# A change to a kernel

A Trainium2 kernel in raw Bass for eight cores. Each change is traced through the code before it is run; then its result is given, and at the end why.

## The inputs

From the reference program:

~~~python
kernel_name = 'mk_seq_postln_d1_jaxref_4096_8fc910'
def setup_inputs(seed: int = 0):
    np.random.seed(seed)
    _w = jnp.asarray
    def _L0_attn_setup():
        import jax, jax.numpy as jnp
        import numpy as np
        import math
        D_MODEL = 2048
        D_STATE = 16
        EXPAND = 2
        D_INNER = D_MODEL * EXPAND
        DT_RANK = math.ceil(D_MODEL / 16)
        BATCH, SEQ_LEN = (2, 512)
        key = jax.random.key(seed)
        ks = jax.random.split(key, 6)
        x = jax.random.normal(ks[0], (BATCH, SEQ_LEN, D_INNER), dtype=jnp.float32)
        A_log = jnp.log(jax.random.uniform(ks[1], (D_INNER, D_STATE), minval=0.5, maxval=16.0, dtype=jnp.float32))
        D = jnp.ones((D_INNER,), dtype=jnp.float32)
        x_proj_w = 0.02 * jax.random.normal(ks[2], (DT_RANK + 2 * D_STATE, D_INNER), dtype=jnp.float32)
        dt_init_std = DT_RANK ** (-0.5)
        dt_proj_w = jax.random.uniform(ks[3], (D_INNER, DT_RANK), minval=-dt_init_std, maxval=dt_init_std, dtype=jnp.float32)
        dt = jnp.exp(jax.random.uniform(ks[4], (D_INNER,), dtype=jnp.float32) * (math.log(0.1) - math.log(0.001)) + math.log(0.001))
        dt = jnp.clip(dt, 0.0001, None)
        dt_proj_b = dt + jnp.log(-jnp.expm1(-dt))
        return {'x': x, 'A_log': A_log, 'D': D, 'x_proj_w': x_proj_w, 'dt_proj_w': dt_proj_w, 'dt_proj_b': dt_proj_b}
    _L0_attn_in = _L0_attn_setup()
    def _L0_ffn_setup():
        import jax, jax.numpy as jnp
        import numpy as np
        QMAX = 127.0
        key = jax.random.key(seed)
        k1, k2 = jax.random.split(key)
        input_act = jax.random.normal(k1, (4, 2048, 4096), dtype=jnp.float32)
        weight = jax.random.normal(k2, (4096, 4096), dtype=jnp.float32) * 0.02
        return {'input_act': input_act, 'weight': weight}
    _L0_ffn_in = _L0_ffn_setup()
    _d = {
        "L0_attn_x": _L0_attn_in["x"],
        "L0_attn_A_log": _L0_attn_in["A_log"],
        "L0_attn_D": _L0_attn_in["D"],
        "L0_attn_x_proj_w": _L0_attn_in["x_proj_w"],
        "L0_attn_dt_proj_w": _L0_attn_in["dt_proj_w"],
        "L0_attn_dt_proj_b": _L0_attn_in["dt_proj_b"],
        "L0_ffn_weight": _L0_ffn_in["weight"],
    }
    _x0 = _d["L0_attn_x"]
    _d["L0_attn_x"] = jax.random.normal(jax.random.fold_in(jax.random.key(seed), 1), (4, 2048, 4096), dtype=_x0.dtype)
    del _x0
    return _d
~~~

## The kernel

This version passes the check below. Parts that the changes do not touch are left out, as marked.

~~~python
from contextlib import ExitStack
import numpy as np
import concourse.bass as bass
import concourse.mybir as mybir
from concourse.bass_utils import run_bass_kernel_spmd
F32 = mybir.dt.float32
BF16 = mybir.dt.bfloat16
F16 = mybir.dt.float16
AF = mybir.ActivationFunctionType
OP = mybir.AluOpType
AX = mybir.AxisListType
MAGIC = 1536.0
EPS = 1e-5
def _build(D, P, L, N, R):
    assert D == 4096 and P == 1024 and L == 1024 and N == 16 and R == 128
    T = P + L
    NT = D // 128
    G = NT * N
    NC8 = L // 128
    XP = R + 2 * N
    NB = D // 128
    NJ = D // 512
    nc = bass.Bass("TRN2", target_bir_lowering=False)
    def dram_in(name, shape, dt=F32):
        return nc.dram_tensor(name, shape, dt, kind="ExternalInput").ap()
    xT = dram_in("xT", [D, T])
# ... lines 27 to 34 left out
    identh_in = dram_in("identh", [128, 128], F16)
    identf_in = dram_in("identf", [128, 128])
    out_hbm = nc.dram_tensor("out", [L, D], F32, kind="ExternalOutput").ap()
    yT_hbm = nc.dram_tensor("yT_st", [L, D], BF16).ap()
    d_hbm = nc.dram_tensor("d_st", [L, D], F32).ap()
    r_hbm = nc.dram_tensor("r_st", [L, D], F32).ap()
    es = ExitStack()
    with es:
        def sem(name):
            return es.enter_context(nc.semaphore(name))
        l_small, l_xw, l_dw = sem("l_small"), sem("l_xw"), sem("l_dw")
        l_x = [sem(f"l_x{k}") for k in range(4)]
        l_w = [sem(f"l_w{k}") for k in range(5)]
        l_h = [sem(f"l_h{k}") for k in range(6)]
        l_u = sem("l_u")
        l_xt = [sem(f"l_xt{k}") for k in range(2)]
        l_yst = [sem(f"l_yst{k}") for k in range(2)]
        l_xe = [sem(f"l_xe{k}") for k in range(2)]
        l_ye = sem("l_ye")
# ... lines 54 to 57 left out
        l_rl = [sem(f"l_rl{k}") for k in range(4)]
        l_out = [sem(f"l_out{k}") for k in range(4)]
        p_xproj, p_bt = sem("p_xproj"), sem("p_bt")
        p_dtp, p_c, p_O, p_y = sem("p_dtp"), sem("p_c"), sem("p_O"), sem("p_y")
        p_T, p_F, p_w = sem("p_T"), sem("p_F"), sem("p_w")
        v_xw, v_xc, v_A, v_bc, v_dtin = sem("v_xw"), sem("v_xc"), sem("v_A"), sem("v_bc"), sem("v_dtin")
        v_BT, v_dg, v_dD = sem("v_BT"), sem("v_dg"), sem("v_dD")
        v_R, v_c, v_O = sem("v_R"), sem("v_c"), sem("v_O")
        v_z, v_nm, v_am, v_qs = sem("v_z"), sem("v_nm"), sem("v_am"), sem("v_qs")
        v_wam, v_wqs, v_ev = sem("v_wam"), sem("v_wqs"), sem("v_ev")
        v_tiny = sem("v_tiny")
# ... lines 69 to 71 left out
        a_exp, a_ln = sem("a_exp"), sem("a_ln")
        a_E, a_dA, a_y = sem("a_E"), sem("a_dA"), sem("a_y")
        a_ssq, a_rs, a_q = sem("a_ssq"), sem("a_rs"), sem("a_q")
        a_wr = sem("a_wr")
        a_wq, a_ev, a_sq, a_fr = sem("a_wq"), sem("a_ev"), sem("a_sq"), sem("a_fr")
        g_dw, g_up, g_uo, g_x, g_w = sem("g_dw"), sem("g_up"), sem("g_uo"), sem("g_x"), sem("g_w")
        g_d, g_eps = sem("g_d"), sem("g_eps")
        def sb(stack, name, cols, dt=F32, parts=128):
            return stack.enter_context(nc.sbuf_tensor(name, [parts, cols], dt))
        def pst(stack, name, cols, dt=F32):
            return stack.enter_context(nc.psum_tensor(name, [128, cols], dt))
        identb = sb(es, "identb_sb", 128, BF16)
# ... lines 84 to 115 left out
        ps_bc = pst(esX, "ps_bc", T)
        esX.close()
        esD = ExitStack()
        bcS = sb(esD, "bcS", T, BF16, 32)
        BT = sb(esD, "BT", 2 * NC8 * 32, BF16)
        diagB = sb(esD, "diagB", N * NC8 * 128, BF16)
        diagC = sb(esD, "diagC", N * NC8 * 128, BF16)
        ones = sb(esD, "ones", P, BF16)
        xt = [sb(esD, f"xt{k}", T) for k in range(2)]
        ebuf = sb(esD, "ebuf", 1024)
        dts = [sb(esD, f"dts{k}", T) for k in range(3)]
        tot = [sb(esD, f"tot{k}", 1) for k in range(2)]
        up = [sb(esD, f"up{k}", P, BF16) for k in range(2)]
        uo = sb(esD, "uo", L, BF16)
        uT = [sb(esD, f"uT{k}", L, BF16) for k in range(2)]
        x16 = [sb(esD, f"x16{k}", L, BF16) for k in range(2)]
        dD = [sb(esD, f"dD{k}", 128, BF16) for k in range(2)]
        Er = [sb(esD, f"Er{k}", P, BF16) for k in range(3)]
        wr = [sb(esD, f"wr{k}", P, BF16) for k in range(5)]
        wT = [sb(esD, f"wT{k}", P, BF16) for k in range(5)]
        dAr = [sb(esD, f"dAr{k}", L, BF16) for k in range(3)]
        hr = [sb(esD, f"hr{k}", L, BF16) for k in range(6)]
        hT = [sb(esD, f"hT{k}", L, BF16) for k in range(6)]
        carry = sb(esD, "carry", 2 * N)
        yT16 = [sb(esD, f"yT16{k}", L, BF16) for k in range(2)]
        ps_O = [pst(esD, f"ps_O{k}", L) for k in range(2)]
        ps_y = pst(esD, "ps_y", L)
        ps_dt = pst(esD, "ps_dt", 512)
        ps_c = pst(esD, "ps_c", 512)
# ... lines 145 to 161 left out
        rl = [Wn[k][:] for k in range(2)]
        rl += [slab[0][:, k * 2 * D : (k + 1) * 2 * D].bitcast(F32) for k in range(2)]
        PL = N + 5
        y_at, c_at = {}, {}
        for p in range(PL - 3, G):
            c_at.setdefault(p - PL + 3 + (p % N == 0), []).append(p)
        for k in range(G):
            y_at.setdefault(k - k % N + max(k % N + 3, 5 + (k % N) // 2), []).append(k)
        def sE(tt):
            return 2 * tt if tt < 4 else tt + 4
        def sW(b):
            return 2 * b + 1 if b < 4 else b + 8
        def kE(tt, grp):
            return 4 * sE(tt) + grp
        def kW(b, grp):
            return 4 * sW(b) + grp
        blk = es.enter_context(nc.Block())
        @blk.sync
        def _(sp):
# ... lines 181 to 187 left out
            for i in range(NT):
                k = i % 4
                if i >= 4:
                    if i % 2 == 0:
                        sp.wait_ge(v_xc, (i - 4) // 2 + 1)
                    else:
                        sp.wait_ge(a_xc, (i - 4) // 2 + 1)
                sp.dma_start(out=xld[k][:], in_=xT[i * 128 : (i + 1) * 128, :]).then_inc(l_x[k], 16)
                if i == 3:
                    sp.dma_start(out=dwf[:], in_=dtw_in[:]).then_inc(l_dw, 16)
            sp.wait_ge(p_xproj, NT)
            sp.wait_ge(g_dw, 1)
            for i in range(2):
                sp.dma_start(out=xt[i][:], in_=xT[i * 128 : (i + 1) * 128, :]).then_inc(l_xt[i], 16)
            def by_piece(t):
                return t[:].rearrange("p (c d) -> p c d", d=128)
            def turn_u(i):
                sp.wait_ge(g_uo, i + 1)
                if i >= 2:
                    sp.wait_ge(p_O, N * (i - 1))
                sp.dma_start(out=by_piece(uT[i % 2]), in_=uo[:], transpose=True).then_inc(l_u, 16)
            def turn_w(p):
                sp.wait_ge(g_w, p + 1)
                if p >= 5:
                    sp.wait_ge(p_c, p - 4)
                sp.dma_start(out=by_piece(wT[p % 5]), in_=wr[p % 5][:], transpose=True).then_inc(l_w[p % 5], 16)
            def turn_h(g):
                sp.wait_ge(v_O, g + 1)
                if g >= 6:
                    sp.wait_ge(p_y, g - 5)
                sp.dma_start(out=by_piece(hT[g % 6]), in_=hr[g % 6][:], transpose=True).then_inc(l_h[g % 6], 16)
            def store_y(i):
                sp.wait_ge(a_y, i + 1)
                sp.dma_start(
                    out=bass.AP(yT_hbm.tensor, i * 128, [[D, 128], [128 * D, NC8], [1, 128]]),
                    in_=yT16[i % 2][:],
                ).then_inc(l_yst[i % 2], 16)
            turn_u(0)
            for p in range(PL):
                turn_w(p)
            sp.wait_ge(g_x, 1)
            sp.dma_start(out=xt[0][:], in_=xT[2 * 128 : 3 * 128, :]).then_inc(l_xt[0], 16)
            for g in range(G):
                i, n = divmod(g, N)
                if g + PL < G:
                    turn_w(g + PL)
                turn_h(g)
                if n == 6 and i >= 1:
                    store_y(i - 1)
                if n == 8 and i + 1 < NT:
                    turn_u(i + 1)
                if n == 9 and i + 3 < NT:
                    sp.wait_ge(g_x, i + 2)
                    sp.dma_start(out=xt[(i + 3) % 2][:],
                                 in_=xT[(i + 3) * 128 : (i + 4) * 128, :]).then_inc(l_xt[(i + 3) % 2], 16)
            store_y(NT - 1)
            sp.wait_ge(a_y, NT)
            def load_x(tt):
                if tt >= 2:
                    sp.wait_ge(l_dst[tt % 2], 16 * (tt // 2))
                    sp.wait_ge(a_q, tt - 1)
                sp.dma_start(out=xe[tt % 2], in_=x_own[tt * 128 : (tt + 1) * 128, :]).then_inc(l_xe[tt % 2], 16)
            def load_y(tt):
                if tt >= 1:
                    sp.wait_ge(v_z, tt)
                sp.dma_start(out=ye[:], in_=yT_hbm[tt * 128 : (tt + 1) * 128, :]).then_inc(l_ye, 16)
# ... lines 254 to 281 left out
        def _(pe):
# ... lines 283 to 302 left out
            def dt_proj(i, c):
                if i == 0 and c == 0:
                    pe.wait_ge(v_dtin, 1)
                    pe.wait_ge(a_dtin, 1)
                    pe.wait_ge(g_dw, 1)
                if 4 * i + c > 0:
                    pe.wait_ge(a_exp, 4 * i + c)
                pe.matmul(ps_dt[:], dtw16[:, i * 128 : (i + 1) * 128], dtin[:, c * 512 : (c + 1) * 512],
                          start=True, stop=True).then_inc(p_dtp, 1)
            def last_state(p):
                i, n = divmod(p, N)
                if p == 0:
                    pe.wait_ge(v_BT, 1)
                if n == 0 and i >= 1:
                    pe.wait_ge(v_c, i)
                pe.wait_ge(l_w[p % 5], 16 * (p // 5 + 1))
                o = (i % 2) * N + n
                for c in range(NC8):
                    mm = pe.matmul(ps_c[:, o : o + 1], wT[p % 5][:, c * 128 : (c + 1) * 128],
                                   BT[:, c * 32 + n : c * 32 + n + 1], start=(c == 0), stop=(c == NC8 - 1))
                mm.then_inc(p_c, 1)
            def scan_input(g):
                i, n = divmod(g, N)
                if n == 0:
                    pe.wait_ge(l_u, 16 * (i + 1))
                if i == 0:
                    pe.wait_ge(v_dg, 2 * n + 1)
                if g >= 2:
                    pe.wait_ge(v_O, g - 1)
                for c in range(NC8):
                    o = (n * NC8 + c) * 128
                    mm = pe.matmul(ps_O[g % 2][:, c * 128 : (c + 1) * 128], uT[i % 2][:, c * 128 : (c + 1) * 128],
                                   diagB[:, o : o + 128], start=True, stop=True)
                mm.then_inc(p_O, 1)
            def sum_states(g):
                i, n = divmod(g, N)
                if n == 0:
                    if i >= 1:
                        pe.wait_ge(a_y, i)
                    pe.wait_ge(g_x, i + 1)
                    pe.wait_ge(v_dD, i + 1)
                    for c in range(NC8):
                        pe.matmul(ps_y[:, c * 128 : (c + 1) * 128], x16[i % 2][:, c * 128 : (c + 1) * 128],
                                  dD[i % 2][:], start=(c % 4 == 0), stop=False)
                if i == 0:
                    pe.wait_ge(v_dg, 2 * n + 2)
                pe.wait_ge(l_h[g % 6], 16 * (g // 6 + 1))
                for c in range(NC8):
                    o = (n * NC8 + c) * 128
                    mm = pe.matmul(ps_y[:, c * 128 : (c + 1) * 128], diagC[:, o : o + 128],
                                   hT[g % 6][:, c * 128 : (c + 1) * 128], start=False,
                                   stop=(n == N - 1 and c % 4 == 3))
                mm.then_inc(p_y, 1)
            for c in range(4):
                dt_proj(0, c)
            for c in range(4):
                dt_proj(1, c)
            for p in range(PL - 3):
                last_state(p)
            scan_input(0)
            for g in range(G + 3):
                i, n = divmod(g, N)
                if g + 1 < G:
                    scan_input(g + 1)
                for p in c_at.get(g, []):
                    last_state(p)
                for k in y_at.get(g, []):
                    sum_states(k)
                if i + 2 < NT and n in (0, 1, 4, 5):
                    dt_proj(i + 2, (0, 1, 4, 5).index(n))
            pe.wait_ge(a_y, NT)
            def free_T(k):
                if k >= 2:
                    if k % 2 == 0:
                        pe.wait_ge(v_ev, k // 2)
                    else:
                        pe.wait_ge(a_ev, k // 2)
# ... lines 380 to 449 left out
        def _(act):
# ... lines 451 to 461 left out
            def exp_dt(i, c):
                act.wait_ge(p_dtp, 4 * i + c + 1)
                if c % 2 == 0 and 2 * i + c // 2 > 0:
                    act.wait_ge(a_ln, 2 * i + c // 2)
                act.activation(ebuf[:, (c % 2) * 512 : (c % 2 + 1) * 512], ps_dt[:], AF.Exp,
                               bias=dtb[:, i : i + 1]).then_inc(a_exp, 1)
            def ln_dt(i, half):
                act.wait_ge(a_exp, 4 * i + 2 * half + 2)
                if half == 0:
                    if i >= 2:
                        act.wait_ge(v_R, i - 1)
                    if i >= 3:
                        act.wait_ge(a_E, N * (i - 2))
                    act.activation(dts[i % 3][:, 0:P], ebuf[:], AF.Ln, bias=1.0,
                                   accum_out=tot[i % 2][:]).then_inc(a_ln, 1)
                else:
                    if i >= 3:
                        act.wait_ge(a_dA, N * (i - 2))
                        act.wait_ge(g_uo, i - 2)
                    act.activation(dts[i % 3][:, P:T], ebuf[:], AF.Ln, bias=1.0).then_inc(a_ln, 1)
            def prepare(i):
                exp_dt(i, 0)
                exp_dt(i, 1)
                ln_dt(i, 0)
                exp_dt(i, 2)
                exp_dt(i, 3)
                ln_dt(i, 1)
            def decay_prefix(p):
                i, n = divmod(p, N)
                if n == 0:
                    act.wait_ge(v_R, i + 1)
                if p >= 3:
                    act.wait_ge(g_w, p - 2)
                act.activation(Er[p % 3][:], dts[i % 3][:, 0:P], AF.Exp,
                               scale=A_sb[:, p : p + 1]).then_inc(a_E, 1)
            def decay_own(g):
                i, n = divmod(g, N)
                if n == 0:
                    act.wait_ge(a_ln, 2 * i + 2)
                if g >= 3:
                    act.wait_ge(v_O, g - 2)
                act.activation(dAr[g % 3][:], dts[i % 3][:, P:T], AF.Exp,
                               scale=A_sb[:, g : g + 1]).then_inc(a_dA, 1)
            def evac_y(i):
                act.wait_ge(p_y, N * (i + 1))
                if i >= 2:
                    act.wait_ge(l_yst[i % 2], 16 * (i // 2))
                act.activation(yT16[i % 2][:], ps_y[:], AF.Copy).then_inc(a_y, 1)
            act.wait_ge(v_dtin, 1)
            act.wait_ge(g_dw, 1)
            act.wait_ge(v_A, 1)
# ... lines 513 to 547 left out
            def quant_x(tt):
                act.wait_ge(v_qs, tt + 1)
                act.activation(qb[sE(tt) % 2][:], xe[tt % 2], AF.Copy, scale=dqs[:, tt : tt + 1],
                               bias=MAGIC).then_inc(a_q, 1)
# ... lines 552 to 561 left out
            def evac_q(tt, grp):
                k = kE(tt, grp)
                act.wait_ge(p_T, k + 1)
                dst = bass.AP(xqT, grp * 8 * L + tt * 128, [[NT * L, 128], [L, 8], [1, 128]])
                act.activation(dst, ps_T[k % 2][:].rearrange("p (a b) -> p a b", b=128), AF.Copy,
                               bias=-MAGIC).then_inc(a_ev, 1)
# ... lines 568 to 576 left out
            def scale_rows(jg):
                act.wait_ge(p_w, jg + 1)
                if jg >= 2:
                    act.wait_ge(v_fo, NC8 * (jg - 1))
                act.activation(wscR[jg % 2][:], ps_W[:], AF.Copy).then_inc(a_wr, 1)
# ... lines 582 to 588 left out
            def final_scale(tt):
                f = tt * 8
                act.wait_ge(v_var, tt + 1)
                act.activation(fst[:, f + 4 : f + 5], fst[:, f + 3 : f + 4], AF.Ln, bias=eps_sb[:]).then_inc(a_fr, 1)
                act.wait_ge(a_fr, 2 * tt + 1)
                act.activation(fst[:, f + 5 : f + 6], fst[:, f + 4 : f + 5], AF.Exp, scale=-0.5).then_inc(a_fr, 1)
            def store_out(tt):
                act.wait_ge(v_n, tt + 1)
                act.dma_start(out=out_hbm[tt * 128 : (tt + 1) * 128, :], in_=rl[tt % 4]).then_inc(l_out[tt % 4], 16)
# ... lines 598 to 641 left out
        def _(v):
            tiny = [0]
            def step(ins):
                ins.then_inc(v_tiny, 1)
                tiny[0] += 1
                v.wait_ge(v_tiny, tiny[0])
# ... lines 648 to 656 left out
            v.wait_ge(p_xproj, NT)
            v.wait_ge(g_dw, 1)
            v.wait_ge(a_A, 1)
            v.tensor_copy(bcS[:], ps_bc[0:32, :]).then_inc(v_bc, 1)
            v.tensor_copy(dtin[:, 1024:T], ps_dtin[:, 1024:T]).then_inc(v_dtin, 1)
            v.wait_ge(p_bt, 1)
            v.memset(ones[:], 1.0)
            v.tensor_copy(BT[:], ps_c[:].bitcast(BF16)[:, 0:512]).then_inc(v_BT, 1)
            def reverse_sum(i):
                v.wait_ge(a_ln, 2 * i + 1)
                v.wait_ge(g_up, i + 1)
                nc.vector.tensor_tensor_scan(dts[i % 3][:, 0:P], ones[:], dts[i % 3][:, 0:P], tot[i % 2][:],
                                             OP.mult, OP.subtract).then_inc(v_R, 1)
            def diagonals(n):
                eye = bass.AP(identb, 0, [[128, 128], [0, NC8], [1, 128]])
                for k, dst in ((n, diagB), (N + n, diagC)):
                    col = bass.AP(BT, NC8 * 32 + k, [[2 * NC8 * 32, 128], [32, NC8], [0, 128]])
                    v.tensor_tensor(dst[:, n * L : (n + 1) * L].rearrange("p (c t) -> p c t", t=128), eye, col,
                                    OP.mult).then_inc(v_dg, 1)
            def diag_D(i):
                if i >= 2:
                    v.wait_ge(p_y, N * (i - 2) + 1)
                v.tensor_scalar_mul(dD[i % 2][:], identb[:], dvec[:, i : i + 1]).then_inc(v_dD, 1)
            def take_carry(i):
                v.wait_ge(p_c, N * (i + 1))
                if i >= 2:
                    v.wait_ge(v_O, N * (i - 1))
                o = (i % 2) * N
                v.tensor_copy(carry[:, o : o + N], ps_c[:, o : o + N]).then_inc(v_c, 1)
            def scan(g):
                i, n = divmod(g, N)
                v.wait_ge(a_dA, g + 1)
                v.wait_ge(p_O, g + 1)
                if g >= 6:
                    v.wait_ge(l_h[g % 6], 16 * (g // 6))
                if n == 0:
                    v.wait_ge(v_c, i + 1)
                o = g % (2 * N)
                nc.vector.tensor_tensor_scan(hr[g % 6][:], dAr[g % 3][:], ps_O[g % 2][:], carry[:, o : o + 1],
                                             OP.mult, OP.add).then_inc(v_O, 1)
            v.wait_ge(v_BT, 1)
            reverse_sum(0)
            for n in range(12):
                diagonals(n)
            reverse_sum(1)
            for n in range(12, N):
                diagonals(n)
            diag_D(0)
            take_carry(0)
            for g in range(G):
                i, n = divmod(g, N)
                scan(g)
                if n == 8 and i + 2 < NT:
                    reverse_sum(i + 2)
                if n == 10 and i + 1 < NT:
# ... lines 712 to 728 left out
            def act_scale(tt):
                v.wait_ge(a_rs, 2 * tt + 2)
                nc.vector.scalar_tensor_tensor(asc[:, tt : tt + 1], damax[:, tt : tt + 1], 1.0 / 127.0,
                                               drstd[:, tt : tt + 1], OP.mult, OP.mult).then_inc(v_asc, 1)
# ... lines 733 to 740 left out
            def evac_q(tt, grp):
                k = kE(tt, grp)
                v.wait_ge(p_T, k + 1)
                dst = bass.AP(xqT, grp * 8 * L + tt * 128, [[NT * L, 128], [L, 8], [1, 128]])
                v.tensor_scalar_add(dst, ps_T[k % 2][:].rearrange("p (a b) -> p a b", b=128),
                                    -MAGIC).then_inc(v_ev, 1)
# ... lines 747 to 842 left out
        def _(g_):
            g_.memset(eps_sb[:], EPS).then_inc(g_eps, 1)
            g_.wait_ge(l_dw, 16)
            g_.tensor_copy(dtw16[:], dwf[:]).then_inc(g_dw, 1)
            def prefix_u(i):
                g_.wait_ge(a_ln, 2 * i + 1)
                g_.wait_ge(l_xt[i % 2], 16 * (i // 2 + 1))
                if i >= 2:
                    g_.wait_ge(g_w, N * (i - 1))
                g_.tensor_tensor(up[i % 2][:], dts[i % 3][:, 0:P], xt[i % 2][:, 0:P], OP.mult).then_inc(g_up, 1)
            def own_u(i):
                g_.wait_ge(a_ln, 2 * i + 2)
                if i >= 1:
                    g_.wait_ge(l_u, 16 * i)
                g_.tensor_tensor(uo[:], dts[i % 3][:, P:T], xt[i % 2][:, P:T], OP.mult).then_inc(g_uo, 1)
            def cast_x(i):
                if i >= 2:
                    g_.wait_ge(p_y, N * (i - 2) + 1)
                g_.tensor_copy(x16[i % 2][:], xt[i % 2][:, P:T]).then_inc(g_x, 1)
            def weigh(p):
                i, n = divmod(p, N)
                g_.wait_ge(a_E, p + 1)
                if n == 0:
                    g_.wait_ge(g_up, i + 1)
                if p >= 5:
                    g_.wait_ge(l_w[p % 5], 16 * (p // 5))
                g_.tensor_tensor(wr[p % 5][:], Er[p % 3][:], up[i % 2][:], OP.mult).then_inc(g_w, 1)
            prefix_u(0)
            own_u(0)
            for p in range(5):
                weigh(p)
            prefix_u(1)
            cast_x(0)
            for p in range(5, PL):
                weigh(p)
            for g in range(G):
                i, n = divmod(g, N)
                if g + PL < G:
                    weigh(g + PL)
                if n == 4 and i + 2 < NT:
                    prefix_u(i + 2)
# ... lines 884 to 887 left out
            def centre(tt):
                g_.wait_ge(v_nm, tt + 1)
                g_.tensor_scalar(xe[tt % 2], xe[tt % 2], 1.0, nmean[:, tt : tt + 1], OP.mult, OP.add).then_inc(g_d, 1)
                g_.wait_ge(g_d, tt + 1)
                g_.dma_start(out=d_hbm[tt * 128 : (tt + 1) * 128, :], in_=xe[tt % 2]).then_inc(l_dst[tt % 2], 16)
# ... lines 893 to 903 left out
            def store_r(q):
                jg, tt = divmod(q, NC8)
                g_.wait_ge(v_r, q + 1)
                g_.dma_start(out=bass.AP(r_hbm.tensor, tt * 128 * D + jg * 512, [[D, 128], [1, 512]]),
                             in_=dch[q % 4][:]).then_inc(l_rst[q % 4], 16)
# ... lines 909 to 923 left out
_NC_CACHE = {}
def kernel(L0_attn_x, L0_attn_A_log, L0_attn_D, L0_attn_x_proj_w,
# ... lines 926 to 928 left out
    B, Tfull, Dm = x.shape
    A_log = np.asarray(L0_attn_A_log, np.float32)
    N = A_log.shape[1]
    R = np.asarray(L0_attn_dt_proj_w).shape[1]
    P = Tfull // 2
    L = Tfull // 2
    NT = Dm // 128
# ... lines 936 to 939 left out
    def by_tile(a):
        a = np.asarray(a, np.float32).reshape(NT, 128, -1)
        return np.ascontiguousarray(a.transpose(1, 0, 2).reshape(128, -1))
# ... lines 943 to 948 left out
    identb = np.eye(128, dtype=np.float32).astype(ml_dtypes.bfloat16)
# ... lines 950 to 954 left out
        xT = np.zeros((Dm, P + L), np.float32)
# ... lines 956 to 970 left out
~~~

## The check

Each version is built for the chip and then run in the instruction-level simulator with its race detector on. The run must end, and the outputs must be finite and agree with the reference within bounds. A version can fail by a data race, a semaphore race, a deadlock, NaN or inf, wrong values, a read of memory that it has not written, or a refusal by the build. The simulator fills memory that was never written with NaN and refuses most reads of bytes that still belong to an earlier tile.

## Change 1, to the kernel above

~~~diff
--- before.py
+++ after.py
@@ -35,6 +35,7 @@
     identh_in = dram_in("identh", [128, 128], F16)
     identf_in = dram_in("identf", [128, 128])
     out_hbm = nc.dram_tensor("out", [L, D], F32, kind="ExternalOutput").ap()
+    c_hbm = nc.dram_tensor("c_st", [3, L], BF16).ap()
     yT_hbm = nc.dram_tensor("yT_st", [L, D], BF16).ap()
     d_hbm = nc.dram_tensor("d_st", [L, D], F32).ap()
     r_hbm = nc.dram_tensor("r_st", [L, D], F32).ap()
@@ -46,8 +47,9 @@
         l_x = [sem(f"l_x{k}") for k in range(4)]
         l_w = [sem(f"l_w{k}") for k in range(5)]
         l_h = [sem(f"l_h{k}") for k in range(6)]
-        l_u = sem("l_u")
-        l_xt = [sem(f"l_xt{k}") for k in range(2)]
+        l_u, l_up = sem("l_u"), sem("l_up")
+        l_cst, l_C = sem("l_cst"), sem("l_C")
+        l_xp, l_xo = sem("l_xp"), sem("l_xo")
         l_yst = [sem(f"l_yst{k}") for k in range(2)]
         l_xe = [sem(f"l_xe{k}") for k in range(2)]
         l_ye = sem("l_ye")
@@ -58,11 +60,11 @@
         l_rl = [sem(f"l_rl{k}") for k in range(4)]
         l_out = [sem(f"l_out{k}") for k in range(4)]
         p_xproj, p_bt = sem("p_xproj"), sem("p_bt")
-        p_dtp, p_c, p_O, p_y = sem("p_dtp"), sem("p_c"), sem("p_O"), sem("p_y")
+        p_dtp, p_c, p_P, p_O, p_y = sem("p_dtp"), sem("p_c"), sem("p_P"), sem("p_O"), sem("p_y")
         p_T, p_F, p_w = sem("p_T"), sem("p_F"), sem("p_w")
         v_xw, v_xc, v_A, v_bc, v_dtin = sem("v_xw"), sem("v_xc"), sem("v_A"), sem("v_bc"), sem("v_dtin")
         v_BT, v_dg, v_dD = sem("v_BT"), sem("v_dg"), sem("v_dD")
-        v_R, v_c, v_O = sem("v_R"), sem("v_c"), sem("v_O")
+        v_R, v_c, v_P, v_O, v_w = sem("v_R"), sem("v_c"), sem("v_P"), sem("v_O"), sem("v_w")
         v_z, v_nm, v_am, v_qs = sem("v_z"), sem("v_nm"), sem("v_am"), sem("v_qs")
         v_wam, v_wqs, v_ev = sem("v_wam"), sem("v_wqs"), sem("v_ev")
         v_tiny = sem("v_tiny")
@@ -75,6 +77,7 @@
         a_wr = sem("a_wr")
         a_wq, a_ev, a_sq, a_fr = sem("a_wq"), sem("a_ev"), sem("a_sq"), sem("a_fr")
         g_dw, g_up, g_uo, g_x, g_w = sem("g_dw"), sem("g_up"), sem("g_uo"), sem("g_x"), sem("g_w")
+        g_c = sem("g_c")
         g_d, g_eps = sem("g_d"), sem("g_eps")
         def sb(stack, name, cols, dt=F32, parts=128):
             return stack.enter_context(nc.sbuf_tensor(name, [parts, cols], dt))
@@ -116,29 +119,35 @@
         ps_bc = pst(esX, "ps_bc", T)
         esX.close()
         esD = ExitStack()
-        bcS = sb(esD, "bcS", T, BF16, 32)
         BT = sb(esD, "BT", 2 * NC8 * 32, BF16)
         diagB = sb(esD, "diagB", N * NC8 * 128, BF16)
         diagC = sb(esD, "diagC", N * NC8 * 128, BF16)
         ones = sb(esD, "ones", P, BF16)
-        xt = [sb(esD, f"xt{k}", T) for k in range(2)]
+        xp, xo = sb(esD, "xp", P), sb(esD, "xo", L)
         ebuf = sb(esD, "ebuf", 1024)
-        dts = [sb(esD, f"dts{k}", T) for k in range(3)]
+        dtp = [sb(esD, f"dtp{k}", P) for k in range(2)]
+        dto = [sb(esD, f"dto{k}", L) for k in range(3)]
         tot = [sb(esD, f"tot{k}", 1) for k in range(2)]
         up = [sb(esD, f"up{k}", P, BF16) for k in range(2)]
+        upT = [sb(esD, f"upT{k}", P, BF16) for k in range(2)]
         uo = sb(esD, "uo", L, BF16)
+        Crep = sb(esD, "Crep", 3 * L, BF16)
+        gz = [sb(esD, f"gz{k}", L, BF16) for k in range(2)]
         uT = [sb(esD, f"uT{k}", L, BF16) for k in range(2)]
         x16 = [sb(esD, f"x16{k}", L, BF16) for k in range(2)]
         dD = [sb(esD, f"dD{k}", 128, BF16) for k in range(2)]
-        Er = [sb(esD, f"Er{k}", P, BF16) for k in range(3)]
+        Er = [sb(esD, f"Er{k}", P, BF16) for k in range(4)]
         wr = [sb(esD, f"wr{k}", P, BF16) for k in range(5)]
         wT = [sb(esD, f"wT{k}", P, BF16) for k in range(5)]
         dAr = [sb(esD, f"dAr{k}", L, BF16) for k in range(3)]
         hr = [sb(esD, f"hr{k}", L, BF16) for k in range(6)]
         hT = [sb(esD, f"hT{k}", L, BF16) for k in range(6)]
         carry = sb(esD, "carry", 2 * N)
-        yT16 = [sb(esD, f"yT16{k}", L, BF16) for k in range(2)]
-        ps_O = [pst(esD, f"ps_O{k}", L) for k in range(2)]
+        carryZ = sb(esD, "carryZ", 2 * 3)
+        yTs = sb(esD, "yTs", 2 * L, BF16)
+        yT16 = [yTs[:, k * L : (k + 1) * L] for k in range(2)]
+        bcS = yTs[0:32, :]
+        ps_I = [pst(esD, f"ps_I{k}", L) for k in range(2)]
         ps_y = pst(esD, "ps_y", L)
         ps_dt = pst(esD, "ps_dt", 512)
         ps_c = pst(esD, "ps_c", 512)
@@ -162,9 +171,31 @@
         rl = [Wn[k][:] for k in range(2)]
         rl += [slab[0][:, k * 2 * D : (k + 1) * 2 * D].bitcast(F32) for k in range(2)]
         PL = N + 5
+        ZN = (4, 9, 14)
+        def is_z(k):
+            return k % N in ZN
+        def nz(k):
+            return 3 * (k // N) + sum(1 for z in ZN if z < k % N)
+        def nx(k):
+            return k - nz(k)
+        turned, n_h = [0] * 6, []
+        for k in range(G):
+            turned[k % 6] += not is_z(k)
+            n_h.append(turned[k % 6])
+        items, slot_items = [("P", p) for p in range(PL) if is_z(p)], {}
+        for k in range(G):
+            here = ([("P", k + PL)] if k + PL < G and is_z(k + PL) else []) + [("O", k)]
+            slot_items[k] = here
+            items += here
+        place = {it: k for k, it in enumerate(items)}
+        diag_order = [("P", z) for z in ZN]
+        for k in range(N):
+            diag_order += [("B", k)] if k in ZN else [("B", k), ("C", k)]
+        diag_at = {it: k for k, it in enumerate(diag_order)}
         y_at, c_at = {}, {}
         for p in range(PL - 3, G):
-            c_at.setdefault(p - PL + 3 + (p % N == 0), []).append(p)
+            if not is_z(p):
+                c_at.setdefault(p - PL + 3 + (p % N == 0), []).append(p)
         for k in range(G):
             y_at.setdefault(k - k % N + max(k % N + 3, 5 + (k % N) // 2), []).append(k)
         def sE(tt):
@@ -195,10 +226,23 @@
                 sp.dma_start(out=xld[k][:], in_=xT[i * 128 : (i + 1) * 128, :]).then_inc(l_x[k], 16)
                 if i == 3:
                     sp.dma_start(out=dwf[:], in_=dtw_in[:]).then_inc(l_dw, 16)
+            sp.wait_ge(v_bc, 1)
+            for k, z in enumerate(ZN):
+                sp.dma_start(out=c_hbm[k : k + 1, :], in_=bcS[N + z : N + z + 1, P:T]).then_inc(l_cst, 16)
             sp.wait_ge(p_xproj, NT)
             sp.wait_ge(g_dw, 1)
-            for i in range(2):
-                sp.dma_start(out=xt[i][:], in_=xT[i * 128 : (i + 1) * 128, :]).then_inc(l_xt[i], 16)
+            def load_xp(i):
+                if i >= 1:
+                    sp.wait_ge(g_up, i)
+                sp.dma_start(out=xp[:], in_=xT[i * 128 : (i + 1) * 128, 0:P]).then_inc(l_xp, 16)
+            def load_xo(i):
+                if i >= 1:
+                    sp.wait_ge(g_x, i)
+                sp.dma_start(out=xo[:], in_=xT[i * 128 : (i + 1) * 128, P:T]).then_inc(l_xo, 16)
+            load_xp(0)
+            load_xo(0)
+            sp.wait_ge(l_cst, 48)
+            sp.dma_start(out=Crep[:], in_=bass.AP(c_hbm.tensor, 0, [[0, 128], [1, 3 * L]])).then_inc(l_C, 16)
             def by_piece(t):
                 return t[:].rearrange("p (c d) -> p c d", d=128)
             def turn_u(i):
@@ -206,11 +250,20 @@
                 if i >= 2:
                     sp.wait_ge(p_O, N * (i - 1))
                 sp.dma_start(out=by_piece(uT[i % 2]), in_=uo[:], transpose=True).then_inc(l_u, 16)
+            def turn_up(i):
+                sp.wait_ge(g_up, i + 1)
+                if i >= 2:
+                    sp.wait_ge(p_P, 3 * (i - 1))
+                sp.dma_start(out=by_piece(upT[i % 2]), in_=up[i % 2][:], transpose=True).then_inc(l_up, 16)
             def turn_w(p):
-                sp.wait_ge(g_w, p + 1)
-                if p >= 5:
-                    sp.wait_ge(p_c, p - 4)
-                sp.dma_start(out=by_piece(wT[p % 5]), in_=wr[p % 5][:], transpose=True).then_inc(l_w[p % 5], 16)
+                k = nx(p)
+                if p < PL:
+                    sp.wait_ge(v_w, k + 1)
+                else:
+                    sp.wait_ge(g_w, k + 1 - nx(PL))
+                if k >= 5:
+                    sp.wait_ge(p_c, k - 4)
+                sp.dma_start(out=by_piece(wT[k % 5]), in_=wr[k % 5][:], transpose=True).then_inc(l_w[k % 5], 16)
             def turn_h(g):
                 sp.wait_ge(v_O, g + 1)
                 if g >= 6:
@@ -220,26 +273,34 @@
                 sp.wait_ge(a_y, i + 1)
                 sp.dma_start(
                     out=bass.AP(yT_hbm.tensor, i * 128, [[D, 128], [128 * D, NC8], [1, 128]]),
-                    in_=yT16[i % 2][:],
+                    in_=yT16[i % 2],
                 ).then_inc(l_yst[i % 2], 16)
+            load_xp(1)
+            turn_up(0)
             turn_u(0)
             for p in range(PL):
-                turn_w(p)
-            sp.wait_ge(g_x, 1)
-            sp.dma_start(out=xt[0][:], in_=xT[2 * 128 : 3 * 128, :]).then_inc(l_xt[0], 16)
+                if not is_z(p):
+                    turn_w(p)
+                if p == 8:
+                    turn_up(1)
+            load_xp(2)
+            load_xo(1)
             for g in range(G):
                 i, n = divmod(g, N)
-                if g + PL < G:
+                if g + PL < G and not is_z(g + PL):
                     turn_w(g + PL)
-                turn_h(g)
+                if not is_z(g):
+                    turn_h(g)
+                if n == 7 and i + 2 < NT:
+                    turn_up(i + 2)
                 if n == 6 and i >= 1:
                     store_y(i - 1)
                 if n == 8 and i + 1 < NT:
                     turn_u(i + 1)
-                if n == 9 and i + 3 < NT:
-                    sp.wait_ge(g_x, i + 2)
-                    sp.dma_start(out=xt[(i + 3) % 2][:],
-                                 in_=xT[(i + 3) * 128 : (i + 4) * 128, :]).then_inc(l_xt[(i + 3) % 2], 16)
+                if n == 6 and i + 3 < NT:
+                    load_xp(i + 3)
+                if n == 9 and i + 2 < NT:
+                    load_xo(i + 2)
             store_y(NT - 1)
             sp.wait_ge(a_y, NT)
             def load_x(tt):
@@ -315,25 +376,51 @@
                     pe.wait_ge(v_BT, 1)
                 if n == 0 and i >= 1:
                     pe.wait_ge(v_c, i)
-                pe.wait_ge(l_w[p % 5], 16 * (p // 5 + 1))
+                k = nx(p)
+                pe.wait_ge(l_w[k % 5], 16 * (k // 5 + 1))
                 o = (i % 2) * N + n
                 for c in range(NC8):
-                    mm = pe.matmul(ps_c[:, o : o + 1], wT[p % 5][:, c * 128 : (c + 1) * 128],
+                    mm = pe.matmul(ps_c[:, o : o + 1], wT[k % 5][:, c * 128 : (c + 1) * 128],
                                    BT[:, c * 32 + n : c * 32 + n + 1], start=(c == 0), stop=(c == NC8 - 1))
                 mm.then_inc(p_c, 1)
+            def free_I(it):
+                k = place[it]
+                if k >= 2:
+                    kind, b = items[k - 2]
+                    if kind == "P":
+                        pe.wait_ge(v_P, nz(b) + 1)
+                    else:
+                        pe.wait_ge(v_O, b + 1)
+                return ps_I[k % 2]
+            def prefix_input(p):
+                i, n = divmod(p, N)
+                pe.wait_ge(l_up, 16 * (i + 1))
+                if i == 0:
+                    pe.wait_ge(v_dg, diag_at[("P", n)] + 1)
+                ps = free_I(("P", p))
+                for c in range(NC8):
+                    o = (n * NC8 + c) * 128
+                    mm = pe.matmul(ps[:, c * 128 : (c + 1) * 128], upT[i % 2][:, c * 128 : (c + 1) * 128],
+                                   diagC[:, o : o + 128], start=True, stop=True)
+                mm.then_inc(p_P, 1)
             def scan_input(g):
                 i, n = divmod(g, N)
                 if n == 0:
                     pe.wait_ge(l_u, 16 * (i + 1))
                 if i == 0:
-                    pe.wait_ge(v_dg, 2 * n + 1)
-                if g >= 2:
-                    pe.wait_ge(v_O, g - 1)
+                    pe.wait_ge(v_dg, diag_at[("B", n)] + 1)
+                ps = free_I(("O", g))
                 for c in range(NC8):
                     o = (n * NC8 + c) * 128
-                    mm = pe.matmul(ps_O[g % 2][:, c * 128 : (c + 1) * 128], uT[i % 2][:, c * 128 : (c + 1) * 128],
+                    mm = pe.matmul(ps[:, c * 128 : (c + 1) * 128], uT[i % 2][:, c * 128 : (c + 1) * 128],
                                    diagB[:, o : o + 128], start=True, stop=True)
                 mm.then_inc(p_O, 1)
+            def fill(it):
+                kind, k = it
+                if kind == "P":
+                    prefix_input(k)
+                else:
+                    scan_input(k)
             def sum_states(g):
                 i, n = divmod(g, N)
                 if n == 0:
@@ -344,26 +431,41 @@
                     for c in range(NC8):
                         pe.matmul(ps_y[:, c * 128 : (c + 1) * 128], x16[i % 2][:, c * 128 : (c + 1) * 128],
                                   dD[i % 2][:], start=(c % 4 == 0), stop=False)
-                if i == 0:
-                    pe.wait_ge(v_dg, 2 * n + 2)
-                pe.wait_ge(l_h[g % 6], 16 * (g // 6 + 1))
-                for c in range(NC8):
-                    o = (n * NC8 + c) * 128
-                    mm = pe.matmul(ps_y[:, c * 128 : (c + 1) * 128], diagC[:, o : o + 128],
-                                   hT[g % 6][:, c * 128 : (c + 1) * 128], start=False,
-                                   stop=(n == N - 1 and c % 4 == 3))
-                mm.then_inc(p_y, 1)
+                if is_z(g):
+                    pe.wait_ge(g_c, nz(g) + 1)
+                    for c in range(NC8):
+                        mm = pe.matmul(ps_y[:, c * 128 : (c + 1) * 128], gz[nz(g) % 2][:, c * 128 : (c + 1) * 128],
+                                       identb[:], start=False, stop=(n == N - 1 and c % 4 == 3))
+                    mm.then_inc(p_y, 1)
+                else:
+                    if i == 0:
+                        pe.wait_ge(v_dg, diag_at[("C", n)] + 1)
+                    pe.wait_ge(l_h[g % 6], 16 * n_h[g])
+                    for c in range(NC8):
+                        o = (n * NC8 + c) * 128
+                        mm = pe.matmul(ps_y[:, c * 128 : (c + 1) * 128], diagC[:, o : o + 128],
+                                       hT[g % 6][:, c * 128 : (c + 1) * 128], start=False,
+                                       stop=(n == N - 1 and c % 4 == 3))
+                    mm.then_inc(p_y, 1)
             for c in range(4):
                 dt_proj(0, c)
             for c in range(4):
                 dt_proj(1, c)
+            ahead = items[: place[("O", 0)] + 1]
+            fill(ahead[0])
+            fill(ahead[1])
+            ahead = ahead[2:]
             for p in range(PL - 3):
-                last_state(p)
-            scan_input(0)
+                if is_z(p):
+                    fill(ahead.pop(0))
+                else:
+                    last_state(p)
+            for it in ahead:
+                fill(it)
             for g in range(G + 3):
                 i, n = divmod(g, N)
-                if g + 1 < G:
-                    scan_input(g + 1)
+                for it in slot_items.get(g + 1, []):
+                    fill(it)
                 for p in c_at.get(g, []):
                     last_state(p)
                 for k in y_at.get(g, []):
@@ -470,15 +572,15 @@
                 if half == 0:
                     if i >= 2:
                         act.wait_ge(v_R, i - 1)
-                    if i >= 3:
-                        act.wait_ge(a_E, N * (i - 2))
-                    act.activation(dts[i % 3][:, 0:P], ebuf[:], AF.Ln, bias=1.0,
+                    if i >= 2:
+                        act.wait_ge(a_E, N * (i - 1))
+                    act.activation(dtp[i % 2][:], ebuf[:], AF.Ln, bias=1.0,
                                    accum_out=tot[i % 2][:]).then_inc(a_ln, 1)
                 else:
                     if i >= 3:
                         act.wait_ge(a_dA, N * (i - 2))
                         act.wait_ge(g_uo, i - 2)
-                    act.activation(dts[i % 3][:, P:T], ebuf[:], AF.Ln, bias=1.0).then_inc(a_ln, 1)
+                    act.activation(dto[i % 3][:], ebuf[:], AF.Ln, bias=1.0).then_inc(a_ln, 1)
             def prepare(i):
                 exp_dt(i, 0)
                 exp_dt(i, 1)
@@ -490,9 +592,15 @@
                 i, n = divmod(p, N)
                 if n == 0:
                     act.wait_ge(v_R, i + 1)
-                if p >= 3:
-                    act.wait_ge(g_w, p - 2)
-                act.activation(Er[p % 3][:], dts[i % 3][:, 0:P], AF.Exp,
+                if p >= 4:
+                    b = p - 4
+                    if is_z(b):
+                        act.wait_ge(v_P, nz(b) + 1)
+                    elif b < PL:
+                        act.wait_ge(v_w, nx(b) + 1)
+                    else:
+                        act.wait_ge(g_w, nx(b) + 1 - nx(PL))
+                act.activation(Er[p % 4][:], dtp[i % 2][:], AF.Exp,
                                scale=A_sb[:, p : p + 1]).then_inc(a_E, 1)
             def decay_own(g):
                 i, n = divmod(g, N)
@@ -500,13 +608,13 @@
                     act.wait_ge(a_ln, 2 * i + 2)
                 if g >= 3:
                     act.wait_ge(v_O, g - 2)
-                act.activation(dAr[g % 3][:], dts[i % 3][:, P:T], AF.Exp,
+                act.activation(dAr[g % 3][:], dto[i % 3][:], AF.Exp,
                                scale=A_sb[:, g : g + 1]).then_inc(a_dA, 1)
             def evac_y(i):
                 act.wait_ge(p_y, N * (i + 1))
                 if i >= 2:
                     act.wait_ge(l_yst[i % 2], 16 * (i // 2))
-                act.activation(yT16[i % 2][:], ps_y[:], AF.Copy).then_inc(a_y, 1)
+                act.activation(yT16[i % 2], ps_y[:], AF.Copy).then_inc(a_y, 1)
             act.wait_ge(v_dtin, 1)
             act.wait_ge(g_dw, 1)
             act.wait_ge(v_A, 1)
@@ -657,7 +765,7 @@
             v.wait_ge(p_xproj, NT)
             v.wait_ge(g_dw, 1)
             v.wait_ge(a_A, 1)
-            v.tensor_copy(bcS[:], ps_bc[0:32, :]).then_inc(v_bc, 1)
+            v.tensor_copy(bcS, ps_bc[0:32, :]).then_inc(v_bc, 1)
             v.tensor_copy(dtin[:, 1024:T], ps_dtin[:, 1024:T]).then_inc(v_dtin, 1)
             v.wait_ge(p_bt, 1)
             v.memset(ones[:], 1.0)
@@ -665,20 +773,40 @@
             def reverse_sum(i):
                 v.wait_ge(a_ln, 2 * i + 1)
                 v.wait_ge(g_up, i + 1)
-                nc.vector.tensor_tensor_scan(dts[i % 3][:, 0:P], ones[:], dts[i % 3][:, 0:P], tot[i % 2][:],
+                nc.vector.tensor_tensor_scan(dtp[i % 2][:], ones[:], dtp[i % 2][:], tot[i % 2][:],
                                              OP.mult, OP.subtract).then_inc(v_R, 1)
-            def diagonals(n):
+            def diagonals(it):
+                kind, n = it
+                k = n if kind == "P" else NC8 * 32 + n if kind == "B" else NC8 * 32 + N + n
+                dst = diagB if kind == "B" else diagC
                 eye = bass.AP(identb, 0, [[128, 128], [0, NC8], [1, 128]])
-                for k, dst in ((n, diagB), (N + n, diagC)):
-                    col = bass.AP(BT, NC8 * 32 + k, [[2 * NC8 * 32, 128], [32, NC8], [0, 128]])
-                    v.tensor_tensor(dst[:, n * L : (n + 1) * L].rearrange("p (c t) -> p c t", t=128), eye, col,
-                                    OP.mult).then_inc(v_dg, 1)
+                col = bass.AP(BT, k, [[2 * NC8 * 32, 128], [32, NC8], [0, 128]])
+                v.tensor_tensor(dst[:, n * L : (n + 1) * L].rearrange("p (c t) -> p c t", t=128), eye, col,
+                                OP.mult).then_inc(v_dg, 1)
+            def weigh_first(p):
+                i, n = divmod(p, N)
+                k = nx(p)
+                v.wait_ge(a_E, p + 1)
+                if n == 0:
+                    v.wait_ge(g_up, i + 1)
+                if k >= 5:
+                    v.wait_ge(l_w[k % 5], 16 * (k // 5))
+                v.tensor_tensor(wr[k % 5][:], Er[p % 4][:], up[i % 2][:], OP.mult).then_inc(v_w, 1)
+            def last_state_z(p):
+                i, n = divmod(p, N)
+                o = (i % 2) * 3 + ZN.index(n)
+                v.wait_ge(a_E, p + 1)
+                v.wait_ge(p_P, nz(p) + 1)
+                if i >= 2:
+                    v.wait_ge(v_O, N * (i - 2) + n + 1)
+                nc.vector.scalar_tensor_tensor(Er[p % 4][:], Er[p % 4][:], 1.0, ps_I[place[("P", p)] % 2][:],
+                                               OP.mult, OP.mult, accum_out=carryZ[:, o : o + 1]).then_inc(v_P, 1)
             def diag_D(i):
                 if i >= 2:
                     v.wait_ge(p_y, N * (i - 2) + 1)
                 v.tensor_scalar_mul(dD[i % 2][:], identb[:], dvec[:, i : i + 1]).then_inc(v_dD, 1)
             def take_carry(i):
-                v.wait_ge(p_c, N * (i + 1))
+                v.wait_ge(p_c, nx(N * (i + 1)))
                 if i >= 2:
                     v.wait_ge(v_O, N * (i - 1))
                 o = (i % 2) * N
@@ -688,23 +816,42 @@
                 v.wait_ge(a_dA, g + 1)
                 v.wait_ge(p_O, g + 1)
                 if g >= 6:
-                    v.wait_ge(l_h[g % 6], 16 * (g // 6))
-                if n == 0:
-                    v.wait_ge(v_c, i + 1)
-                o = g % (2 * N)
-                nc.vector.tensor_tensor_scan(hr[g % 6][:], dAr[g % 3][:], ps_O[g % 2][:], carry[:, o : o + 1],
+                    if is_z(g - 6):
+                        v.wait_ge(g_c, nz(g - 6) + 1)
+                    else:
+                        v.wait_ge(l_h[g % 6], 16 * n_h[g - 6])
+                if is_z(g):
+                    v.wait_ge(v_P, nz(g) + 1)
+                    o = (i % 2) * 3 + ZN.index(n)
+                    first = carryZ[:, o : o + 1]
+                else:
+                    if n == 0:
+                        v.wait_ge(v_c, i + 1)
+                    o = g % (2 * N)
+                    first = carry[:, o : o + 1]
+                nc.vector.tensor_tensor_scan(hr[g % 6][:], dAr[g % 3][:], ps_I[place[("O", g)] % 2][:], first,
                                              OP.mult, OP.add).then_inc(v_O, 1)
             v.wait_ge(v_BT, 1)
+            for it in diag_order[:3]:
+                diagonals(it)
             reverse_sum(0)
-            for n in range(12):
-                diagonals(n)
-            reverse_sum(1)
-            for n in range(12, N):
-                diagonals(n)
+            left = diag_order[3:]
+            for p in range(PL):
+                if is_z(p):
+                    last_state_z(p)
+                else:
+                    weigh_first(p)
+                if p == 11:
+                    reverse_sum(1)
+                diagonals(left.pop(0))
+            for it in left:
+                diagonals(it)
             diag_D(0)
             take_carry(0)
             for g in range(G):
                 i, n = divmod(g, N)
+                if g + PL < G and is_z(g + PL):
+                    last_state_z(g + PL)
                 scan(g)
                 if n == 8 and i + 2 < NT:
                     reverse_sum(i + 2)
@@ -846,38 +993,49 @@
             g_.tensor_copy(dtw16[:], dwf[:]).then_inc(g_dw, 1)
             def prefix_u(i):
                 g_.wait_ge(a_ln, 2 * i + 1)
-                g_.wait_ge(l_xt[i % 2], 16 * (i // 2 + 1))
+                g_.wait_ge(l_xp, 16 * (i + 1))
                 if i >= 2:
-                    g_.wait_ge(g_w, N * (i - 1))
-                g_.tensor_tensor(up[i % 2][:], dts[i % 3][:, 0:P], xt[i % 2][:, 0:P], OP.mult).then_inc(g_up, 1)
+                    g_.wait_ge(l_up, 16 * (i - 1))
+                    g_.wait_ge(v_w, min(nx(N * (i - 1)), nx(PL)))
+                    if i >= 3:
+                        g_.wait_ge(g_w, nx(N * (i - 1)) - nx(PL))
+                g_.tensor_tensor(up[i % 2][:], dtp[i % 2][:], xp[:], OP.mult).then_inc(g_up, 1)
             def own_u(i):
                 g_.wait_ge(a_ln, 2 * i + 2)
+                g_.wait_ge(l_xo, 16 * (i + 1))
                 if i >= 1:
                     g_.wait_ge(l_u, 16 * i)
-                g_.tensor_tensor(uo[:], dts[i % 3][:, P:T], xt[i % 2][:, P:T], OP.mult).then_inc(g_uo, 1)
+                g_.tensor_tensor(uo[:], dto[i % 3][:], xo[:], OP.mult).then_inc(g_uo, 1)
             def cast_x(i):
                 if i >= 2:
                     g_.wait_ge(p_y, N * (i - 2) + 1)
-                g_.tensor_copy(x16[i % 2][:], xt[i % 2][:, P:T]).then_inc(g_x, 1)
+                g_.tensor_copy(x16[i % 2][:], xo[:]).then_inc(g_x, 1)
             def weigh(p):
                 i, n = divmod(p, N)
+                k = nx(p)
                 g_.wait_ge(a_E, p + 1)
                 if n == 0:
                     g_.wait_ge(g_up, i + 1)
-                if p >= 5:
-                    g_.wait_ge(l_w[p % 5], 16 * (p // 5))
-                g_.tensor_tensor(wr[p % 5][:], Er[p % 3][:], up[i % 2][:], OP.mult).then_inc(g_w, 1)
+                g_.wait_ge(l_w[k % 5], 16 * (k // 5))
+                g_.tensor_tensor(wr[k % 5][:], Er[p % 4][:], up[i % 2][:], OP.mult).then_inc(g_w, 1)
+            def times_C(g):
+                z = nz(g)
+                if z == 0:
+                    g_.wait_ge(l_C, 16)
+                if z >= 2:
+                    g_.wait_ge(p_y, (z - 2) // 3 * N + ZN[(z - 2) % 3] + 1)
+                g_.wait_ge(v_O, g + 1)
+                o = (z % 3) * L
+                g_.tensor_tensor(gz[z % 2][:], hr[g % 6][:], Crep[:, o : o + L], OP.mult).then_inc(g_c, 1)
             prefix_u(0)
             own_u(0)
-            for p in range(5):
-                weigh(p)
             prefix_u(1)
             cast_x(0)
-            for p in range(5, PL):
-                weigh(p)
             for g in range(G):
                 i, n = divmod(g, N)
-                if g + PL < G:
+                if g >= 1 and is_z(g - 1):
+                    times_C(g - 1)
+                if g + PL < G and not is_z(g + PL):
                     weigh(g + PL)
                 if n == 4 and i + 2 < NT:
                     prefix_u(i + 2)
~~~

### Trace

1. The hunks in order.
   - DRAM `c_hbm` [3, L].
   - Semaphores `l_up, l_cst, l_C, l_xp, l_xo, p_P, v_P, v_w, g_c`; `l_xt` goes.
   - SBUF: `xt` becomes `xp`/`xo`, and `dts` becomes two `dtp` and three `dto`. `upT`, `Crep`, `gz` and `carryZ` are added, `Er` goes from 3 to 4, and `bcS` becomes rows 0:32 of `yTs`, which also holds `yT16`. `ps_O` is renamed `ps_I`.
   - Tables for n in (4, 9, 14): `nz`, `nx`, `n_h`, `items`, `diag_order`.
   - Sync: C rows out and back, split x loads, `turn_up`, renumbered `turn_w`, `turn_h` skipped for z.
   - PE: `prefix_input`, `free_I`, z branch in `sum_states`.
   - ACT: two-slot `dtp`, four-slot `Er`.
   - Vector: `weigh_first`, `last_state_z`, reordered diagonals.
   - GpSimd: new waits and `times_C`.

2. Space. Changes per partition: `bcS` -4096, `xt` -8192, `dts` -4096, `upT` +4096, `Crep` +6144, `gz` +4096, `Er` +2048, `carryZ` +24. Net growth is 24 bytes. The outer buffers are not printed, so the full total cannot be formed. PSUM is 2+2+2+1+1 = 8 banks, as before.

3. Do the new addresses hit setup buffers still in use? Vector writes `bcS` after `p_xproj` NT, `g_dw` and `a_A`. Sync touches `xp`, `xo` and `Crep` only after `v_bc`, hence after all three. Closed.

4. Can `evac_y(0)` overwrite `bcS` early? The row copies end in `l_cst` 48, which precedes the `Crep` load (`l_C` 16), then `times_C`, `g_c`, and `p_y` 16, which ACT waits for. The three stores share one semaphore, but only the full 48 is waited for. C row k is `bcS[N+z]`, columns P:T, and `(z % 3) * L` picks it.

5. Arithmetic of the z states. `("P", n)` takes BT at offset n, the prefix B, into `diagC[n]`, and no ("C", z) is built, so nothing overwrites it. The matmul gives up[d,s]·B[s]. `last_state_z` multiplies by `Er` and sums into `carryZ`. It has one PSUM tensor input, one SBUF tensor input and an fp32 accumulator, within the Trainium skill's limit of one PSUM tensor input on VectorE. Output side: `gz` [d,t] against `identb` gives [t,d], the layout of `ps_y`.

6. Does `take_carry` read unwritten columns? It still copies 16 columns of `ps_c`, and 4, 9, 14 are no longer matmul outputs. `BT` is copied from `ps_c` as 512 bf16, which covers fp32 columns 0 to 255, so columns 0 to 31 hold finite transpose data. Later `start=True` matmuls clear bits, not data, per the Trainium skill's PSUM page. z scans use `carryZ`, so those values go nowhere.

7. `ps_I` ring. Items are P4, P9, P14, P20, O0, O1, ... PE fills P4 and P9, then P14 at p=4, P20 at p=9, O0 at p=14. P14 waits `v_P` 1, P20 waits 2, O0 waits 3, O1 waits 4. Vector consumes in the same order. Middle: slot 15 is P36 then O15. P36 waits for scan 13, O15 for scan 14, O16 for P36, and vector runs `last_state_z(36)` before `scan(15)`. No cycle.

8. Startup. PE does `dt_proj(1, c)` before any P, so a decay that needs `v_P` before `prepare(1)` would hang. The first is `decay_prefix(8)`. ACT's order is not printed, but the old GpSimd code did only five weighs before `prefix_u(1)`, so old `decay_prefix(8)` (needing `g_w` 6) already had to follow `prepare(1)`. `decay_prefix(7)` now needs `v_w` 4, which vector reaches alone. At the end of startup `last_state_z(20)` needs `a_E` 21, and `decay_prefix(20)` needs `v_w` 14, which is `weigh_first(16)`. Fine.

9. `dtp` with two slots. `ln_dt(2,0)` waits `a_E` 16 on ACT itself. Is `decay_prefix(15)` issued earlier? PE issues `dt_proj(2,0)` in slot 0, after `last_state(17)`, which needs decay 17. If ACT sat in `exp_dt(2,0)` before that, the old version would have stalled too. Later, decays run about PL ahead. Closed.

10. `wr` and `wT` renumbering. nx(21) = 17. GpSimd's first weigh is p=21, k=17, slot 2, waiting `l_w[2]` 48: k=2, 7, 12. `turn_w(21)` waits `g_w` 1 and `p_c` 13. `take_carry(0)` waits nx(16) = 13. Consistent.

11. Does GpSimd read `up[1]` at p=21 with no `g_up` wait? It waits `a_E` 22, whose decay followed `v_R` 2, which followed `g_up` 2. Closed. `prefix_u(2)` waits `l_up` 16 and `v_w` 13; `prefix_u(3)` waits `l_up` 32, `v_w` 17, `g_w` 9. Every reader of the slot is covered.

12. Is `l_up` a semaphore race? `turn_up(1)` follows `turn_w(8)`, which waits `p_c` 3. That is behind PE's P4, which waited `l_up` 16. `turn_up(2)` at g=7 comes after `p_c` 19, behind P20, which waited 32. Ordered. `l_xp` and `l_xo` are serialised through `g_up` and `g_x`. `own_u` must precede `cast_x` in the unprinted GpSimd lines, since only `own_u` waits for `l_xo`.

13. `Er` and `hr`. `decay_prefix(p)` waits for the consumer of p-4 in all three cases. `scan(10)` waits `g_c` 1; `times_C(4)` is in GpSimd slot 5 and needs `v_O` 5. Otherwise `n_h` counts real turns per slot. `gz` reuse waits on the right `p_y`; for z=2 that is 5. The last, `times_C(510)`, is issued at g=511. `carryZ` reuse waits for the scan two tiles back.

14. Main-loop dependence on ACT. `last_state_z(g+PL)` precedes `scan(g)` and needs `a_E` g+PL+1. ACT would have to be at `decay_own(g+3)` before that decay to block it. The ACT loop is not printed, so this cannot be settled; with own decay g and prefix decay g+PL in one slot it holds.

15. No printed line yields a fault. The riskiest new access is `last_state_z` before `scan` in the shared `ps_I` ring; `free_I`, with `items` in vector's consumption order, closes it. The remaining doubt is the unprinted ACT order and the near-full SBUF. The forecast is a pass.

Verdict before the run: it passes the check (chance of passing: 82 in 100).

### Result

The version passed the check. It also gave the right result on a Trainium2 chip.

## Why change 1 passed

A near version deadlocked:

~~~text
DeadlockException: Deadlock detected!
simulate(): machine quiescent with 5 timeline(s) still parked — deadlock:
  Core 0: DVE waits for an instruction of its own.
  Core 0: DVE is stuck at I-25365 (EventSemaphore, just before kernel.py:802): v_O (Sem170) is 15 and must be >= 16. DVE I-25370 (TensorScalarPtr, kernel.py:832) would add 1, but comes 5 instructions after this wait, on the same engine; 496 more instructions would add to it.
[cut]
~~~

From that version to this one:

~~~diff
--- before.py
+++ after.py
@@ -799,5 +799,5 @@
                 v.wait_ge(p_P, nz(p) + 1)
                 if i >= 2:
-                    v.wait_ge(v_O, N * (i - 1))
+                    v.wait_ge(v_O, N * (i - 2) + n + 1)
                 nc.vector.scalar_tensor_tensor(Er[p % 4][:], Er[p % 4][:], 1.0, ps_I[place[("P", p)] % 2][:],
                                                OP.mult, OP.mult, accum_out=carryZ[:, o : o + 1]).then_inc(v_P, 1)
~~~

The likeliest place to break was the reuse of `carryZ`, which holds two tiles. In the vector loop, `last_state_z(g + PL)` comes before `scan(g)`, so before it only scans 0 to g-1 have been issued. The first reuse is p = 36 (i = 2, n = 4) at g = 15. Its column was last read by `scan(4)`, and the passing line `v.wait_ge(v_O, N * (i - 2) + n + 1)` asks for 5 when 15 scans precede it. In general it asks for g - 10 with g scans ahead.

The near version asked for `N * (i - 1)`, which is 16. The message says the same: `v_O` is 15, must be >= 16, and an increment stands 5 instructions later on DVE, which is `scan(15)`. The other 496 increments are scans 16 to 511. With that bound n = 4 always fails, since 16i - 16 exceeds 16i - 17, while n = 9 and n = 14 would be met.

The deciding rule comes from the code and the message: a wait on an engine cannot need an increment issued later on that same engine. The passing bound is also strong enough, because `scan(N * (i - 2) + n)` is the last reader of that column.

The trace in hindsight. The forecast was right. Steps 7 and 13 decide it. Step 7 sets `last_state_z(36)` before `scan(15)` but concludes "No cycle" from the `ps_I` waits; step 13 gives the `carryZ` wait half a line and never counts 5 against the 15 scans ahead, the margin on which the near version failed. 

Steps 8, 9 and 14 rest on ACT's unprinted loop, step 12 on unprinted GpSimd lines, step 6 on the unprinted transposes, and steps 2 and 3 on unprinted buffers and users. The pass settles for this build the doubt about ACT's order and the space.

To carry over. When a wait guards the reuse of a double-buffered column and stands ahead of the increments in the same engine's loop, count the increments already issued at the first reuse and at each n, and compare them with the threshold as well as with the last reader.
